# A change to a kernel

A Trainium2 kernel in raw Bass. Each change is traced through the code before it is run; then its result is given, and at the end why.

## The inputs

The reference program's inputs, by name, type and shape:

~~~text
x: float32 [8, 512, 1024]
cond_2048: float32 [8, 1024]
L0_cond_Wq: float32 [16, 512, 32]
L0_cond_Wk: float32 [16, 512, 32]
L0_cond_Wv: float32 [16, 512, 32]
L0_cond_Wo: float32 [512, 512]
L1_cond_coupling: float32 [1024, 1024]
L1_cond_bias: float32 [1024]
~~~

## The kernel

This version passes the check below.

~~~python
import concourse.bass as bass
from concourse import mybir
from contextlib import ExitStack
F32 = mybir.dt.float32
F16 = mybir.dt.float16
I32 = mybir.dt.int32
ALU = mybir.AluOpType
ACT = mybir.ActivationFunctionType
AX = mybir.AxisListType
P = 128
B = 8
T = 512
N = 1024
NC = N // P
KT = T // P
DK = 32
VROW = 2 * DK
COLS = NC * B
BANK = 512
NBANK = 8
HALVES = N // BANK
TILES = BANK // P
MASKED = -1e30
DT, EPS, ALPHA, BETA, CLAMP = 0.01, 0.08, 0.7, 0.8, 20.0
SHIFT = ALPHA / BETA
STAGES = 4
STEPS = T
RISE = DT / 2 * EPS
STEP = [DT / 2, DT / 2, DT, DT / 6]
THIRD = 5592405 / 2 ** 24
G1 = [1 - BETA * RISE, 1.0, 0.0]
G2 = [1 - BETA * RISE * G1[0], -BETA * RISE * G1[1], 1.0]
G3 = [1 - 2 * BETA * RISE * G2[0], -2 * BETA * RISE * G2[1], -2 * BETA * RISE * G2[2]]
P_SUM = [(k == 0) + 2 * G1[k] + 2 * G2[k] + G3[k] for k in range(3)]
Q_SUM = [-DT * RISE * G2[0], 1 - DT * RISE * G2[1], 2 - DT * RISE * G2[2]]
CHUNKS = [(0, 1), (1, 3), (3, 6), (6, 8)]
NCH = len(CHUNKS)
ORDER = [(0, 2), (0, 0), (0, 1), (1, 2), (1, 3), (1, 0), (1, 1), (2, 0), (2, 1), (3, 0), (3, 1), (3, 2),
         (2, 2), (0, 3), (3, 3), (2, 3)]
PARTS = 2
MOVING = 32
PE_STAGES = 2
UNROLLED = 2
TANH_SCALE = 4096.0
COUP_EXP = 14
DRIVE_LOADS = 8
MATRICES = 4
FILLED = MATRICES + 8
STORE_STEPS = 32
def build(nc, x, x_pt, cond, cond_p, wq, wk, wv, wo, coupling_t, bias_p, out_pt):
    ctx = ExitStack()
    with ctx:
        def sb(name, shape, dt=F32):
            return ctx.enter_context(nc.sbuf_tensor(name, shape, dt))
        def sem(name):
            return ctx.enter_context(nc.semaphore(name))
        drive = sb("drive", [P, T + 2, COLS])
        steps = drive[:, 1:1 + T, :]
        drive_cols = drive[:, :, :].rearrange("p t c -> p (t c)")
        coup = sb("coup", [P, NC, PARTS, N], F16)
        tanh_parts = sb("tanh_parts", [P, 2, NC, MOVING], F16)
        xb = sb("xb", [P, KT, N])
        w_qkv = sb("w_qkv", [P, KT, 3 * DK])
        q_aug = sb("q_aug", [P, N])
        k_aug = sb("k_aug", [P, N])
        head_t = sb("head_t", [P, BANK])
        wo_sum = sb("wo_sum", [P, T])
        mask_v = sb("mask_v", [P, N])
        mask_bc = mask_v[0:DK + 1, :]
        v_t = mask_v[VROW:VROW + DK, :]
        v_sb = sb("v_sb", [P, NC, DK])
        probs = sb("probs", [P, 2, N])
        probs_t = sb("probs_t", [P, NC, BANK])
        neg_max = sb("neg_max", [P, NC])
        row_sum = sb("row_sum", [P, NC])
        inv_sum = sb("inv_sum", [P, NC])
        row_scale = sb("row_scale", [P, NC])
        ident = sb("ident", [P, P])
        stack = sb("stack", [P, P // DK, DK])
        stack_sum = sb("stack_sum", [P, DK])
        ones_row = sb("ones_row", [1, P])
        col_max = sb("col_max", [P, NC])
        all_max = sb("all_max", [P, 1])
        top = sb("top", [1, 1])
        power = sb("power", [P, 1])
        inv_power = sb("inv_power", [P, 1])
        coup_scale = sb("coup_scale", [P, 1])
        cond_sb = sb("cond_sb", [P, NC, B])
        bias_sb = sb("bias_sb", [P, NC])
        step_scale = sb("step_scale", [P, STAGES])
        states = iter(range(0, KT * N, COLS))
        def state():
            first = next(states)
            return xb[:, :, :].rearrange("p c n -> p (c n)")[:, first:first + COLS]
        q_st = [state() for s in range(STAGES)]
        q_raw = state()
        half_sum = state()
        tanh_sb = state()
        square = state()
        square0 = state()
        cubic = state()
        base = state()
        z = state()
        z2 = state()
        z3 = state()
        p_st = state()
        p_raw = state()
        bias_b = state()
        drive_b = state()
        drive_p = state()
        g0 = state()
        y = state()
        y_less = state()
        q_share = state()
        rise = [state() for k in (1, 2)]
        q_sum = [state() for k in range(3)]
        p_sum = [state() for k in range(4)]
        z_rest = state()
        ps = ctx.enter_context(nc.psum_tensor("ps", [P, NBANK, BANK], F32))
        score_ps = [ps[:, 0:2, :].rearrange("p a n -> p (a n)"), ps[:, 2:4, :].rearrange("p a n -> p (a n)")]
        turn_ps = [ps[:, 4, :], ps[:, 5, :]]
        head_ps = ps[:, 6, :]
        out_ps = [ps[:, 7, :], ps[:, 6, :]]
        qkv_ps = score_ps[0]
        small_ps = ps[:, 7, :]
        coup_loaded = [sem(f"coup_loaded{c}") for c in range(NC)]
        consts_loaded = sem("consts_loaded")
        wo_loaded = sem("wo_loaded")
        drive_loaded = sem("drive_loaded")
        x_loaded = sem("x_loaded")
        mask_loaded = sem("mask_loaded")
        stored = sem("stored")
        pool_ready = sem("pool_ready")
        stack_ready = sem("stack_ready")
        wo_summed = sem("wo_summed")
        wo_ready = sem("wo_ready")
        maxes_ready = sem("maxes_ready")
        max_turned = sem("max_turned")
        top_ready = sem("top_ready")
        max_spread = sem("max_spread")
        scale_ready = sem("scale_ready")
        coup_high = sem("coup_high")
        coup_low = sem("coup_low")
        setup = sem("setup")
        qkv_done = sem("qkv_done")
        q_ready = sem("q_ready")
        k_ready = sem("k_ready")
        v_copied = sem("v_copied")
        mask_row_ready = sem("mask_row_ready")
        v_turned = sem("v_turned")
        v_ready = sem("v_ready")
        scores_done = sem("scores_done")
        max_ready = sem("max_ready")
        probs_ready = sem("probs_ready")
        turned = [sem("turned0"), sem("turned1")]
        turned_copied = [sem("turned_copied0"), sem("turned_copied1")]
        head_done = sem("head_done")
        head_ready = sem("head_ready")
        inv_ready = sem("inv_ready")
        row_scale_ready = sem("row_scale_ready")
        out_done = sem("out_done")
        out_added = sem("out_added")
        product_done = [sem(f"product_done{j}") for j in range(NCH)]
        half_ready = [sem(f"half_ready{j}") for j in range(NCH)]
        q_next = [sem(f"q_next{j}") for j in range(NCH)]
        tanh_ready = [sem(f"tanh_ready{j}") for j in range(NCH)]
        high_ready = [sem(f"high_ready{j}") for j in range(NCH)]
        parts_ready = [sem(f"parts_ready{j}") for j in range(NCH)]
        square_ready = sem("square_ready")
        cubic_ready = sem("cubic_ready")
        base_ready = sem("base_ready")
        p_ready = sem("p_ready")
        q_share_ready = sem("q_share_ready")
        clipped = sem("clipped")
        square0_ready = sem("square0_ready")
        traced = sem("traced")
        drive_p_ready = sem("drive_p_ready")
        def cols(t, blocks):
            return t[:, B * blocks[0]:B * blocks[1]]
        def by_block(t, blocks):
            return cols(t, blocks).rearrange("p (c b) -> p c b", b=B)
        def product(stage, j, part):
            w = CHUNKS[j][1] - CHUNKS[j][0]
            return ps[:, NCH * (stage % 2) + j, 0:w * MOVING].rearrange(
                "p (c m) -> p c m", m=MOVING)[:, :, B * part:B * (part + 1)]
        def tanh_part(parity, j, part):
            return tanh_parts[:, parity, CHUNKS[j][0]:CHUNKS[j][1], B * part:B * (part + 1)]
        def coup_stage(c):
            first = T - (NC - c) * N // COLS
            return steps[:, first:first + N // COLS, :].rearrange("p t c -> p (t c)")
        def wait_if_any(engine, semaphore, count):
            if not (isinstance(count, int) and count == 0):
                engine.wait_ge(semaphore, count)
        block = ctx.enter_context(nc.Block())
        @block.sync
        def _(sp):
            for i, w in enumerate((wq, wk, wv)):
                sp.dma_start(w_qkv[:, :, DK * i:DK * (i + 1)],
                             w.rearrange("(c p) d -> p c d", p=P)).then_inc(consts_loaded, 16)
            sp.dma_start(cond_sb[:, :, :], cond_p).then_inc(consts_loaded, 16)
            sp.dma_start(bias_sb[:, :], bias_p).then_inc(consts_loaded, 16)
            def load(b):
                wait_if_any(sp, qkv_done, b)
                sp.dma_start(xb[:, :, :], x[bass.ds(b, 1), :, :].rearrange("o (c p) n -> p (o c) n", p=P))\
                  .then_inc(x_loaded, 16)
                wait_if_any(sp, k_ready, b)
                wait_if_any(sp, mask_row_ready, b)
                sp.dma_start(mask_bc[:, :], cond[bass.ds(b, 1), :].broadcast_to([DK + 1, N]))\
                  .then_inc(mask_loaded, 16)
            load(0)
            for c in range(NC):
                sp.dma_start(coup_stage(c), coupling_t[P * c:P * (c + 1), :]).then_inc(coup_loaded[c], 16)
            for i in range(DRIVE_LOADS):
                if i == DRIVE_LOADS - DRIVE_LOADS // 4:
                    sp.wait_ge(coup_high, NC)
                    sp.wait_ge(coup_low, NC)
                s = slice(i * T // DRIVE_LOADS, (i + 1) * T // DRIVE_LOADS)
                sp.dma_start(steps[:, s, :], x_pt[:, s, :]).then_inc(drive_loaded, 16)
            with sp.Fori(1, B) as b:
                load(b)
            with sp.Fori(0, T // STORE_STEPS) as i:
                sp.wait_ge(traced, i * STORE_STEPS + (1 + STORE_STEPS))
                sp.dma_start(out_pt[:, bass.ds(i * STORE_STEPS, STORE_STEPS), :],
                             steps[:, bass.ds(i * STORE_STEPS, STORE_STEPS), :]).then_inc(stored, 16)
            sp.wait_ge(stored, 16 * (T // STORE_STEPS))
        @block.gpsimd
        def _(pool):
            nc.gpsimd.memset(ident[:, :], 0.0).then_inc(pool_ready, 1)
            pool.wait_ge(pool_ready, 1)
            nc.gpsimd.memset(stack[:, :, :], 0.0).then_inc(pool_ready, 1)
            pool.wait_ge(pool_ready, 2)
            nc.gpsimd.affine_select(out=ident[:, :], in_=ident[:, :], compare_op=ALU.not_equal, fill=1.0,
                                    base=0, pattern=[[-1, P]], channel_multiplier=1).then_inc(pool_ready, 1)
            pool.wait_ge(pool_ready, 3)
            nc.gpsimd.affine_select(out=stack[:, :, :], in_=stack[:, :, :], compare_op=ALU.not_equal,
                                    fill=1.0, base=0, pattern=[[-DK, P // DK], [-1, DK]],
                                    channel_multiplier=1).then_inc(pool_ready, 1)
            fills = [(wo_sum[:, :], 0.0), (ones_row[:, :], 1.0), (head_t[:, :], 0.0),
                     (q_aug[:, :], 0.0), (k_aug[:, :], 0.0), (q_aug[DK:DK + 1, :], 1.0),
                     (drive[:, 0, :], 0.0), (drive[:, 1 + T, :], 0.0)]
            for i, (buffer, value) in enumerate(fills):
                pool.wait_ge(pool_ready, 4 + i)
                nc.gpsimd.memset(buffer, value).then_inc(pool_ready, 1)
        @block.scalar
        def _(act):
            act.dma_start(probs[:, :, :].rearrange("p a (c n) -> p (a c) n", n=T),
                          wo.rearrange("(c p) n -> p c n", p=P)).then_inc(wo_loaded, 16)
            def copy_turned(b, t):
                act.wait_ge(turned[1], b * NC + (t + 1))
                q0 = P * (t % TILES)
                if t % TILES == 0:
                    wait_if_any(act, head_done, b * HALVES + t // TILES)
                nc.scalar.activation(probs_t[:, 4:8, q0:q0 + P],
                                     turn_ps[1].rearrange("p (k q) -> p k q", q=P), ACT.Copy)\
                  .then_inc(turned_copied[1], 1)
            def copy_q_v(b):
                act.wait_ge(qkv_done, b + 1)
                nc.scalar.activation(q_aug[0:DK, :], qkv_ps[0:DK, :], ACT.Copy).then_inc(q_ready, 1)
                nc.scalar.activation(v_t[:, :], qkv_ps[2 * DK:3 * DK, :], ACT.Copy).then_inc(v_copied, 1)
            def copy_head(b, half):
                act.wait_ge(head_done, b * HALVES + (half + 1))
                wait_if_any(act, out_done, b * NC + TILES * half)
                nc.scalar.activation(head_t[0:DK, :], head_ps[0:DK, :], ACT.Copy).then_inc(head_ready, 1)
            def attend(b, more):
                for t in range(NC):
                    act.wait_ge(max_ready, b * NC + (t + 1))
                    if t < 2:
                        wait_if_any(act, turned[1], b * NC)
                    else:
                        act.wait_ge(turned[1], b * NC + (t - 1))
                    nc.scalar.activation(probs[:, t % 2, :], score_ps[t % 2], ACT.Exp,
                                         bias=neg_max[:, t:t + 1],
                                         accum_out=row_sum[:, t:t + 1]).then_inc(probs_ready, 1)
                    if t == TILES + 1:
                        copy_head(b, 0)
                    if t >= 1:
                        copy_turned(b, t - 1)
                if more:
                    copy_q_v(b + 1)
                copy_turned(b, NC - 1)
                copy_head(b, 1)
            act.wait_ge(pool_ready, FILLED)
            copy_q_v(0)
            act.wait_ge(scale_ready, 1)
            for c in range(NC):
                nc.scalar.activation(coup[:, c, 0, :], coup_stage(c), ACT.Copy,
                                     scale=coup_scale[:, 0:1]).then_inc(coup_high, 1)
            attend(0, True)
            with act.Fori(1, B - 1) as b:
                attend(b, True)
            attend(B - 1, False)
            def tanh(q, j, count):
                act.wait_ge(q_next[j], count)
                nc.scalar.activation(cols(tanh_sb, CHUNKS[j]), cols(q, CHUNKS[j]), ACT.Tanh)\
                  .then_inc(tanh_ready[j], 1)
            def split_high(parity, j, count):
                act.wait_ge(tanh_ready[j], count)
                nc.scalar.activation(tanh_part(parity, j, 0), by_block(tanh_sb, CHUNKS[j]), ACT.Copy,
                                     scale=TANH_SCALE).then_inc(high_ready[j], 1)
            for j in range(NCH):
                tanh(q_st[0], j, 1)
                split_high(0, j, 1)
            with act.Fori(1, 1 + STAGES * STEPS, STAGES * UNROLLED) as now:
                for u in range(STAGES * UNROLLED):
                    s, parity = u % STAGES, (u + 1) % 2
                    made = act.snap(now + 1)
                    q = q_st[s + 1] if s + 1 < STAGES else q_raw
                    tanh(q, 0, made)
                    tanh(q, 1, made)
                    split_high(parity, 0, made)
                    split_high(parity, 1, made)
                    tanh(q, 2, made)
                    split_high(parity, 2, made)
                    tanh(q, 3, made)
                    if s + 1 < STAGES:
                        nc.scalar.activation(square[:, :], q_st[s + 1][:, :], ACT.Square)\
                          .then_inc(square_ready, 2 if s == 0 else 1)
                    split_high(parity, 3, made)
                    if s == 0:
                        nc.scalar.activation(q_share[:, :], q_st[0][:, :], ACT.Copy, scale=1 - THIRD)\
                          .then_inc(q_share_ready, STAGES)
                    now = made
        @block.tensor
        def _(pe):
            pe.wait_ge(stack_ready, 1)
            pe.wait_ge(wo_loaded, 16)
            wo_rows = probs[:, :, :].rearrange("p a (c n) -> p (a c) n", n=T)
            for c in range(KT):
                last = nc.tensor.matmul(head_ps[0:DK, :], stack_sum[:, :], wo_rows[:, c, :],
                                        start=(c == 0), stop=(c == KT - 1))
            last.then_inc(wo_summed, 1)
            def scores(b, t):
                if t == 1:
                    wait_if_any(pe, probs_ready, b * NC)
                if t >= 2:
                    pe.wait_ge(probs_ready, b * NC + (t - 1))
                for h in range(HALVES):
                    last = nc.tensor.matmul(score_ps[t % 2][:, BANK * h:BANK * (h + 1)],
                                            q_aug[:, P * t:P * (t + 1)], k_aug[:, BANK * h:BANK * (h + 1)],
                                            start=True, stop=True)
                last.then_inc(scores_done, 1)
            def turn(b, t):
                pe.wait_ge(probs_ready, b * NC + (t + 1))
                for h in range(2):
                    if t == 0 and h == 0:
                        pe.wait_ge(v_ready, b + 1)
                    elif t == 0:
                        wait_if_any(pe, turned_copied[h], b * NC)
                    else:
                        pe.wait_ge(turned_copied[h], b * NC + t)
                    for k in range(4):
                        kb = 4 * h + k
                        last = nc.tensor.transpose(turn_ps[h][:, P * k:P * (k + 1)],
                                                   probs[:, t % 2, P * kb:P * (kb + 1)], ident[:, :])
                    last.then_inc(turned[h], 1)
            def head(b, half):
                for h in range(2):
                    pe.wait_ge(turned_copied[h], b * NC + TILES * (half + 1))
                if half == 0:
                    wait_if_any(pe, out_added, b * NC)
                else:
                    pe.wait_ge(out_added, b * NC + TILES)
                for k in range(NC):
                    last = nc.tensor.matmul(head_ps[0:DK, :], v_sb[:, k, :], probs_t[:, k, :],
                                            start=(k == 0), stop=(k == NC - 1))
                last.then_inc(head_done, 1)
            def output(b, t):
                pe.wait_ge(head_ready, b * HALVES + (t // TILES + 1))
                if t % TILES >= 2:
                    pe.wait_ge(out_added, b * NC + (t - 1))
                q0 = P * (t % TILES)
                nc.tensor.matmul(out_ps[t % 2], head_t[:, q0:q0 + P], wo_sum[:, :], start=True, stop=True)\
                  .then_inc(out_done, 1)
            def project(b):
                pe.wait_ge(x_loaded, b * 16 + 16)
                if not isinstance(b, int) or b > 0:
                    pe.wait_ge(probs_ready, b * NC - 1)
                for h in range(HALVES):
                    for c in range(KT):
                        last = nc.tensor.matmul(qkv_ps[0:3 * DK, BANK * h:BANK * (h + 1)], w_qkv[:, c, :],
                                                xb[:, c, BANK * h:BANK * (h + 1)],
                                                start=(c == 0), stop=(c == KT - 1))
                last.then_inc(qkv_done, 1)
            def attend(b, more):
                pe.wait_ge(v_copied, b + 1)
                wait_if_any(pe, turned_copied[0], b * NC)
                pe.wait_ge(q_ready, b + 1)
                pe.wait_ge(k_ready, b + 1)
                pe.wait_ge(mask_row_ready, b + 1)
                scores(b, 0)
                for c in range(NC):
                    last = nc.tensor.transpose(turn_ps[0][:, DK * c:DK * (c + 1)],
                                               v_t[:, P * c:P * (c + 1)],
                                               ident[VROW:VROW + DK, VROW:VROW + DK])
                last.then_inc(v_turned, 1)
                for t in range(1, NC):
                    scores(b, t)
                    if t == TILES + 1:
                        head(b, 0)
                    turn(b, t - 1)
                    if t > TILES + 1:
                        output(b, t - TILES - 2)
                if more:
                    project(b + 1)
                turn(b, NC - 1)
                for t in range(2, TILES):
                    output(b, t)
                head(b, 1)
                for t in range(TILES, NC):
                    output(b, t)
            pe.wait_ge(consts_loaded, 16 * 5)
            project(0)
            pe.wait_ge(maxes_ready, 2)
            pe.wait_ge(pool_ready, FILLED)
            nc.tensor.transpose(small_ps[0:1, 0:P], all_max[:, :], ident[:, :]).then_inc(max_turned, 1)
            pe.wait_ge(top_ready, 1)
            nc.tensor.matmul(small_ps[:, 0:1], ones_row[:, :], top[:, :], start=True, stop=True)\
              .then_inc(max_spread, 1)
            pe.wait_ge(wo_ready, 1)
            attend(0, True)
            with pe.Fori(1, B - 1) as b:
                attend(b, True)
            attend(B - 1, False)
            with pe.Fori(1, 1 + STAGES * STEPS, PE_STAGES) as now:
                for s in range(PE_STAGES):
                    begun = [False] * NCH
                    seen = [False] * NCH
                    left = [NCH] * NCH
                    for place, (kj, j) in enumerate(ORDER):
                        if not seen[kj]:
                            pe.wait_ge(parts_ready[kj], now)
                            seen[kj] = True
                        left[j] -= 1
                        n0, n1 = CHUNKS[j]
                        for n in range(n0, n1):
                            col = MOVING * (n - n0)
                            for k in range(*CHUNKS[kj]):
                                for part in range(PARTS):
                                    last = nc.tensor.matmul(
                                        ps[:, NCH * (s % 2) + j, col:col + MOVING],
                                        coup[:, k, part, P * n:P * (n + 1)],
                                        tanh_parts[:, s % 2, k, :],
                                        start=not begun[j],
                                        stop=(left[j] == 0 and k == CHUNKS[kj][1] - 1 and part == PARTS - 1),
                                        skip_group_check=True)
                                    begun[j] = True
                        if left[j] == 0:
                            last.then_inc(product_done[j], 1)
                        if place == len(ORDER) // 2:
                            after = pe.snap(now + 1)
                    now = after
        @block.vector
        def _(dve):
            V = nc.vector
            def axpy(out, a, factor, c, op1=ALU.add):
                return V.scalar_tensor_tensor(out=out, in0=a, scalar=factor, in1=c, op0=ALU.mult, op1=op1)
            dve.wait_ge(pool_ready, MATRICES)
            V.tensor_reduce(stack_sum[:, :], stack[:, :, :].rearrange("p i d -> p d i"), AX.X, ALU.add)\
             .then_inc(stack_ready, 1)
            dve.wait_ge(wo_summed, 1)
            dve.wait_ge(pool_ready, MATRICES + 1)
            V.tensor_copy(wo_sum[0:DK, :], head_ps[0:DK, :]).then_inc(wo_ready, 1)
            def row_max(b, t):
                dve.wait_ge(scores_done, b * NC + (t + 1))
                V.tensor_reduce(neg_max[:, t:t + 1], score_ps[t % 2], AX.X, ALU.max, negate=True)\
                 .then_inc(max_ready, 1)
            def copy_turned_low(b, t):
                dve.wait_ge(turned[0], b * NC + (t + 1))
                q0 = P * (t % TILES)
                if t % TILES == 0:
                    wait_if_any(dve, head_done, b * HALVES + t // TILES)
                V.tensor_copy(probs_t[:, 0:4, q0:q0 + P], turn_ps[0].rearrange("p (k q) -> p k q", q=P))\
                 .then_inc(turned_copied[0], 1)
            def scale_rows(b, half):
                r = slice(TILES * half, TILES * (half + 1))
                dve.wait_ge(probs_ready, b * NC + TILES * (half + 1))
                V.reciprocal(inv_sum[:, r], row_sum[:, r]).then_inc(inv_ready, 1)
                dve.wait_ge(inv_ready, b * HALVES + (half + 1))
                V.tensor_tensor(row_scale[:, r].rearrange("p (c o) -> p c o", o=1),
                                inv_sum[:, r].rearrange("p (c o) -> p c o", o=1),
                                cond_sb[:, r, bass.ds(b, 1)], ALU.mult).then_inc(row_scale_ready, 1)
            def add_output(b, t):
                dve.wait_ge(out_done, b * NC + (t + 1))
                dve.wait_ge(row_scale_ready, b * HALVES + (t // TILES + 1))
                column = steps[:, :, bass.ds(b + B * t, 1)].rearrange("p t o -> p (t o)")
                axpy(column, out_ps[t % 2], row_scale[:, t:t + 1], column).then_inc(out_added, 1)
            dve.wait_ge(consts_loaded, 16 * 5)
            dve.wait_ge(pool_ready, FILLED)
            def scale_k(b):
                dve.wait_ge(qkv_done, b + 1)
                dve.wait_ge(mask_loaded, b * 16 + 16)
                axpy(k_aug[0:DK, :], qkv_ps[DK:2 * DK, :], DK ** -0.5, mask_bc[0:DK, :], ALU.mult)\
                    .then_inc(k_ready, 1)
                V.tensor_scalar(k_aug[DK:DK + 1, :], mask_bc[DK:DK + 1, :], -MASKED, MASKED, ALU.mult, ALU.add)\
                 .then_inc(mask_row_ready, 1)
            def attend(b, more):
                dve.wait_ge(v_turned, b + 1)
                V.tensor_copy(v_sb[:, :, :].rearrange("p c d -> p (c d)"), turn_ps[0][:, 0:NC * DK])\
                 .then_inc(v_ready, 1)
                for t in range(NC):
                    row_max(b, t)
                    if t >= 1:
                        copy_turned_low(b, t - 1)
                    if t == TILES + 1:
                        scale_rows(b, 0)
                    if t > TILES + 1:
                        if isinstance(b, int) and b == 0:
                            dve.wait_ge(drive_loaded, 16 * DRIVE_LOADS)
                        add_output(b, t - TILES - 2)
                if more:
                    scale_k(b + 1)
                copy_turned_low(b, NC - 1)
                for t in range(2, TILES):
                    add_output(b, t)
                scale_rows(b, 1)
                for t in range(TILES, NC):
                    add_output(b, t)
            for c in range(NC):
                dve.wait_ge(coup_loaded[c], 16)
                last = V.tensor_reduce(col_max[:, c:c + 1], coup_stage(c), AX.X, ALU.max,
                                       apply_absolute_value=True)
            last.then_inc(maxes_ready, 1)
            dve.wait_ge(maxes_ready, 1)
            V.tensor_reduce(all_max[:, :], col_max[:, :], AX.X, ALU.max).then_inc(maxes_ready, 1)
            scale_k(0)
            dve.wait_ge(max_turned, 1)
            V.tensor_reduce(top[:, :], small_ps[0:1, 0:P], AX.X, ALU.max).then_inc(top_ready, 1)
            dve.wait_ge(max_spread, 1)
            V.tensor_scalar(all_max[:, :], small_ps[:, 0:1], 2.0 ** -100, 2.0 ** 100, ALU.max, ALU.min)\
             .then_inc(setup, 1)
            dve.wait_ge(setup, 1)
            V.tensor_scalar(power[:, :].bitcast(I32), all_max[:, :].bitcast(I32), 0x7f800000, None,
                            ALU.bitwise_and).then_inc(setup, 1)
            dve.wait_ge(setup, 2)
            V.reciprocal(inv_power[:, :], power[:, :]).then_inc(setup, 1)
            dve.wait_ge(setup, 3)
            V.tensor_scalar(coup_scale[:, :], inv_power[:, :], 2.0 ** COUP_EXP, None, ALU.mult)\
             .then_inc(scale_ready, 1)
            for s in range(STAGES):
                last = V.tensor_scalar(step_scale[:, s:s + 1], power[:, :], 2.0 ** -COUP_EXP,
                                       STEP[s] / TANH_SCALE, ALU.mult, ALU.mult)
            last.then_inc(setup, 1)
            dve.wait_ge(scale_ready, 1)
            for c in range(NC):
                dve.wait_ge(coup_high, c + 1)
                V.scalar_tensor_tensor(out=coup[:, c, 1, :], in0=coup_stage(c), scalar=coup_scale[:, 0:1],
                                       in1=coup[:, c, 0, :], op0=ALU.mult, op1=ALU.subtract)\
                 .then_inc(coup_low, 1)
            attend(0, True)
            with dve.Fori(1, B - 1) as b:
                attend(b, True)
            attend(B - 1, False)
            V.memset(tanh_parts[:, :, :, :], 0.0)
            V.tensor_copy(q_st[0][:, :], cond_sb[:, :, :].rearrange("p c b -> p (c b)"))
            V.tensor_scalar(p_st[:, :], cond_sb[:, :, :].rearrange("p c b -> p (c b)"), -SHIFT, None, ALU.add)
            V.memset(z[:, :], 0.0).then_inc(setup, 1)
            dve.wait_ge(setup, 5)
            for c in range(NC):
                last = V.tensor_scalar(cols(bias_b, (c, c + 1)), cols(z, (c, c + 1)), bias_sb[:, c:c + 1],
                                       -SHIFT, ALU.add, ALU.add)
            last.then_inc(setup, 1)
            dve.wait_ge(setup, 6)
            for j in range(NCH):
                V.engine_nop().then_inc(q_next[j], 1)
            V.tensor_tensor(drive_b[:, :], steps[:, 0, :], bias_b[:, :], ALU.add).then_inc(setup, 1)
            dve.wait_ge(setup, 7)
            V.tensor_tensor(drive_p[:, :], drive_b[:, :], p_st[:, :], ALU.subtract)\
             .then_inc(drive_p_ready, 1)
            def add_high(s, j, now):
                if j == 0:
                    dve.wait_ge(base_ready, now)
                dve.wait_ge(product_done[j], now)
                axpy(by_block(half_sum, CHUNKS[j]), product(s, j, 0), step_scale[:, s:s + 1],
                     by_block(base, CHUNKS[j])).then_inc(half_ready[j], 1)
            def add_low(s, j, now):
                dve.wait_ge(half_ready[j], now)
                out = q_st[s + 1] if s + 1 < STAGES else q_raw
                axpy(by_block(out, CHUNKS[j]), product(s, j, 1), step_scale[:, s:s + 1],
                     by_block(half_sum, CHUNKS[j])).then_inc(q_next[j], 1)
            def split_low(parity, j, made):
                dve.wait_ge(high_ready[j], made)
                axpy(tanh_part(parity, j, 1), by_block(tanh_sb, CHUNKS[j]), TANH_SCALE,
                     tanh_part(parity, j, 0), ALU.subtract).then_inc(parts_ready[j], 1)
            def cubic_of(stage, count):
                dve.wait_ge(square_ready if stage else square0_ready, count)
                V.scalar_tensor_tensor(out=cubic[:, :], in0=(square if stage else square0)[:, :], scalar=-3.0,
                                       in1=q_st[stage][:, :], op0=ALU.add, op1=ALU.mult)\
                 .then_inc(cubic_ready, 1)
            def base_of(stage, made):
                dve.wait_ge(cubic_ready, made)
                axpy(base[:, :], cubic[:, :], -STEP[stage] / 3, [z, z2, z3, z][stage][:, :])\
                    .then_inc(base_ready, 1)
            def z_of_first():
                axpy(z[:, :], drive_p[:, :], DT / 2, q_st[0][:, :])
            def z_of_second():
                axpy(z2[:, :], g0[:, :], -DT / 2 * RISE, z[:, :])
            def y_of():
                axpy(y[:, :], drive_p[:, :], DT, q_st[0][:, :])
            def y_less_g0():
                axpy(y_less[:, :], g0[:, :], -DT * RISE * G1[0], y[:, :])
            def z_of_third():
                axpy(z3[:, :], rise[0][:, :], -DT * RISE * G1[1], y_less[:, :])
            def rise_of(stage):
                V.tensor_tensor(rise[stage - 1][:, :], q_st[stage][:, :], q_st[0][:, :], ALU.subtract)
            def q_sum_g0():
                axpy(q_sum[0][:, :], g0[:, :], Q_SUM[0] / (DT / 2), drive_p[:, :])
            def q_sum_r1():
                axpy(q_sum[1][:, :], q_sum[0][:, :], DT / 2 / Q_SUM[1], rise[0][:, :])
            def q_sum_r2():
                axpy(q_sum[2][:, :], rise[1][:, :], Q_SUM[2] / Q_SUM[1], q_sum[1][:, :])
            def z_without_last(now):
                dve.wait_ge(q_share_ready, now)
                axpy(z_rest[:, :], q_sum[2][:, :], THIRD * Q_SUM[1], q_share[:, :])
            def z_of_last(made):
                dve.wait_ge(q_next[NCH - 1], made)
                axpy(z[:, :], q_st[3][:, :], THIRD, z_rest[:, :])
            def g0_of():
                axpy(g0[:, :], p_st[:, :], -BETA, q_st[0][:, :])
            def p_sum_g0():
                axpy(p_sum[0][:, :], g0[:, :], P_SUM[0], q_st[0][:, :], ALU.subtract)
            def p_sum_r(k):
                axpy(p_sum[k][:, :], rise[k - 1][:, :], P_SUM[k], p_sum[k - 1][:, :])
            def p_sum_q3():
                V.tensor_tensor(p_sum[3][:, :], p_sum[2][:, :], q_st[3][:, :], ALU.add)
            def p_next():
                axpy(p_raw[:, :], p_sum[3][:, :], DT / 6 * EPS, p_st[:, :])
            def clip_p():
                V.tensor_scalar(p_st[:, :], p_raw[:, :], -CLAMP - SHIFT, CLAMP - SHIFT, ALU.max, ALU.min)\
                 .then_inc(p_ready, STAGES)
            def look_ahead(at):
                V.tensor_tensor(drive_b[:, :], drive_cols[:, bass.ds(at, COLS)], bias_b[:, :], ALU.add)
            def drive_less_p(now):
                dve.wait_ge(p_ready, now)
                V.tensor_tensor(drive_p[:, :], drive_b[:, :], p_st[:, :], ALU.subtract)
            def clip_q(made):
                dve.wait_ge(q_next[NCH - 1], made)
                V.tensor_scalar(q_st[0][:, :], q_raw[:, :], -CLAMP, CLAMP, ALU.max, ALU.min)\
                 .then_inc(clipped, 1)
            def square_of_clipped(steps_done):
                dve.wait_ge(clipped, steps_done)
                V.tensor_tensor(square0[:, :], q_st[0][:, :], q_st[0][:, :], ALU.mult)\
                 .then_inc(square0_ready, 1)
            def trace(at):
                at = drive_cols[:, bass.ds(at, COLS)]
                V.tensor_tensor(at, at, q_st[0][:, :], ALU.add).then_inc(traced, 1)
            dve.wait_ge(drive_p_ready, 1)
            z_of_first()
            V.tensor_tensor(square0[:, :], q_st[0][:, :], q_st[0][:, :], ALU.mult).then_inc(setup, 1)
            for j in range(NCH):
                split_low(0, j, 1)
            dve.wait_ge(setup, 8)
            V.scalar_tensor_tensor(out=cubic[:, :], in0=square0[:, :], scalar=-3.0, in1=q_st[0][:, :],
                                   op0=ALU.add, op1=ALU.mult).then_inc(cubic_ready, 1)
            base_of(0, 1)
            def stage(s, now):
                parity = (s + 1) % 2
                if s == 2:
                    rise_of(2)
                if s == 3:
                    p_sum_q3()
                add_high(s, 0, now)
                add_high(s, 1, now)
                add_low(s, 0, now)
                add_low(s, 1, now)
                if s == 0:
                    g0_of()
                    y_of()
                if s == 1:
                    rise_of(1)
                    p_sum_g0()
                if s == 2:
                    q_sum_r2()
                    p_sum_r(2)
                if s == 3:
                    p_next()
                    look_ahead((now + STAGES) * (COLS // STAGES))
                made = after(now)
                add_high(s, 2, now)
                split_low(parity, 0, made)
                split_low(parity, 1, made)
                add_low(s, 2, now)
                add_high(s, 3, now)
                if s == 0:
                    z_of_second()
                if s == 1:
                    z_of_third()
                if s == 2:
                    z_without_last(now)
                if s == 3:
                    clip_p()
                    steps_done = steps_until(now)
                add_low(s, 3, now)
                if s == 0:
                    y_less_g0()
                if s == 1:
                    q_sum_r1()
                if s == 2:
                    trace((now - 3) * (COLS // STAGES))
                if s == 3:
                    drive_less_p(now)
                    clip_q(made)
                split_low(parity, 2, made)
                if s == 0:
                    q_sum_g0()
                if s == 1:
                    p_sum_r(1)
                if s == 2:
                    z_of_last(made)
                if s == 3:
                    square_of_clipped(steps_done)
                    z_of_first()
                    split_low(parity, 3, made)
                    cubic_of(0, steps_done)
                else:
                    cubic_of(s + 1, made)
                    split_low(parity, 3, made)
                base_of((s + 1) % STAGES, made)
                return made
            def after(now):
                return now + 1 if isinstance(now, int) else dve.snap(now + 1)
            def steps_until(now):
                return now // STAGES if isinstance(now, int) else dve.snap(now >> 2)
            order = [(s + 1) % STAGES for s in range(STAGES)] * UNROLLED
            stage(0, 1)
            with dve.Fori(2, 2 + STAGES * (STEPS - UNROLLED), STAGES * UNROLLED) as now:
                for s in order:
                    now = stage(s, now)
            now = 2 + STAGES * (STEPS - UNROLLED)
            for s in order[:-1]:
                now = stage(s, now)
            trace(STEPS * COLS)
def kernel(x, cond_2048, L0_cond_Wq, L0_cond_Wk, L0_cond_Wv, L0_cond_Wo, L1_cond_coupling, L1_cond_bias):
    import numpy as np
    import concourse.bacc as bacc
    from concourse.bass_utils import run_bass_kernel_spmd
    x, cond, coupling, bias = (np.asarray(a) for a in (x, cond_2048, L1_cond_coupling, L1_cond_bias))
    arrays = {
        "x": x,
        "x_pt": x.reshape(B, T, NC, P).transpose(3, 1, 2, 0).reshape(P, T, COLS),
        "cond": cond,
        "cond_p": cond.reshape(B, NC, P).transpose(2, 1, 0),
        "wq": np.asarray(L0_cond_Wq)[1],
        "wk": np.asarray(L0_cond_Wk)[1],
        "wv": np.asarray(L0_cond_Wv)[1],
        "wo": np.asarray(L0_cond_Wo),
        "coupling_t": coupling.T,
        "bias_p": bias.reshape(NC, P).T,
    }
    arrays = {k: np.ascontiguousarray(a) for k, a in arrays.items()}
    nc = bacc.Bacc("TRN2", target_bir_lowering=False, num_devices=1,
                   dynamic_dma_scratch_size=1024)
    args = [nc.dram_tensor(f"in_{k}", a.shape, mybir.dt.from_np(a.dtype), kind="ExternalInput").ap()
            for k, a in arrays.items()]
    out = nc.dram_tensor("out_pt", (P, T, COLS), F32, kind="ExternalOutput").ap()
    build(nc, *args, out)
    r = run_bass_kernel_spmd(nc, [{f"in_{k}": a for k, a in arrays.items()}], core_ids=[0])
    got = np.asarray(r.results[0]["out_pt"])
    return np.ascontiguousarray(got.reshape(P, T, NC, B).transpose(3, 1, 2, 0).reshape(B, T, N))
~~~

## The check

Each version is built for the chip and then run in the instruction-level simulator with its race detector on. The run must end, and the outputs must be finite and agree with the reference within bounds. A version can fail by a data race, a semaphore race, a deadlock, NaN or inf, wrong values, a read of memory that it has not written, or a refusal by the build. The simulator fills memory that was never written with NaN and refuses most reads of bytes that still belong to an earlier tile. The race detector takes semaphore waits and drains, with what follows from them, as order. Queue order serves between TensorE's matmuls and transposes, except in the row-tile case below; on another engine it does not order a compute instruction's write after an earlier compute instruction's read, whatever the distance. It also counts as data races, when nothing orders them, two engines on one PSUM bank and 32-partition quadrant, reads included; two matmuls from different row tiles of one tiling mode into one bank and quadrant; and two Pool instructions in which different Q7 cores both read or both write the same 16 partitions, the cores being counted from each operand's start partition. A wait on an engine's compute instruction covers its earlier compute instructions. Most reads of SBUF or PSUM bytes last written under another tensor's name are refused, padding included.

## Change 1, to the kernel above

~~~diff
--- before.py
+++ after.py
@@ -33,12 +33,13 @@
 G3 = [1 - 2 * BETA * RISE * G2[0], -2 * BETA * RISE * G2[1], -2 * BETA * RISE * G2[2]]
 P_SUM = [(k == 0) + 2 * G1[k] + 2 * G2[k] + G3[k] for k in range(3)]
 Q_SUM = [-DT * RISE * G2[0], 1 - DT * RISE * G2[1], 2 - DT * RISE * G2[2]]
-CHUNKS = [(0, 1), (1, 3), (3, 6), (6, 8)]
+CHUNKS = [(0, 3), (3, 8)]
 NCH = len(CHUNKS)
-ORDER = [(0, 2), (0, 0), (0, 1), (1, 2), (1, 3), (1, 0), (1, 1), (2, 0), (2, 1), (3, 0), (3, 1), (3, 2),
-         (2, 2), (0, 3), (3, 3), (2, 3)]
+ORDER = [(0, 0), (0, 1), (1, 0), (1, 1)]
 PARTS = 2
-MOVING = 32
+SQ = 32
+STRIPS = P // SQ
+ROWS = PARTS * B
 PE_STAGES = 2
 UNROLLED = 2
 TANH_SCALE = 4096.0
@@ -57,8 +58,9 @@
         drive = sb("drive", [P, T + 2, COLS])
         steps = drive[:, 1:1 + T, :]
         drive_cols = drive[:, :, :].rearrange("p t c -> p (t c)")
-        coup = sb("coup", [P, NC, PARTS, N], F16)
-        tanh_parts = sb("tanh_parts", [P, 2, NC, MOVING], F16)
+        coup = sb("coup", [P, NC, PARTS, STRIPS, NC, SQ], F16)
+        tanh_parts = sb("tanh_parts", [P, 2, NC, ROWS], F16)
+        turned_sums = sb("turned_sums", [P, NC, SQ])
         xb = sb("xb", [P, KT, N])
         w_qkv = sb("w_qkv", [P, KT, 3 * DK])
         q_aug = sb("q_aug", [P, N])
@@ -161,6 +163,7 @@
         out_done = sem("out_done")
         out_added = sem("out_added")
         product_done = [sem(f"product_done{j}") for j in range(NCH)]
+        product_turned = [sem(f"product_turned{j}") for j in range(NCH)]
         half_ready = [sem(f"half_ready{j}") for j in range(NCH)]
         q_next = [sem(f"q_next{j}") for j in range(NCH)]
         tanh_ready = [sem(f"tanh_ready{j}") for j in range(NCH)]
@@ -179,15 +182,18 @@
             return t[:, B * blocks[0]:B * blocks[1]]
         def by_block(t, blocks):
             return cols(t, blocks).rearrange("p (c b) -> p c b", b=B)
-        def product(stage, j, part):
+        def product(stage, j):
             w = CHUNKS[j][1] - CHUNKS[j][0]
-            return ps[:, NCH * (stage % 2) + j, 0:w * MOVING].rearrange(
-                "p (c m) -> p c m", m=MOVING)[:, :, B * part:B * (part + 1)]
+            return ps[:, NCH * (stage % 2) + j, 0:w * SQ]
+        def turned_sum(j, part):
+            return turned_sums[:, CHUNKS[j][0]:CHUNKS[j][1], B * part:B * (part + 1)]
         def tanh_part(parity, j, part):
             return tanh_parts[:, parity, CHUNKS[j][0]:CHUNKS[j][1], B * part:B * (part + 1)]
         def coup_stage(c):
             first = T - (NC - c) * N // COLS
             return steps[:, first:first + N // COLS, :].rearrange("p t c -> p (t c)")
+        def coup_strip(c, g):
+            return coup_stage(c).rearrange("p (c g i) -> p g c i", g=STRIPS, i=SQ)[:, g, :, :]
         def wait_if_any(engine, semaphore, count):
             if not (isinstance(count, int) and count == 0):
                 engine.wait_ge(semaphore, count)
@@ -283,8 +289,10 @@
             copy_q_v(0)
             act.wait_ge(scale_ready, 1)
             for c in range(NC):
-                nc.scalar.activation(coup[:, c, 0, :], coup_stage(c), ACT.Copy,
-                                     scale=coup_scale[:, 0:1]).then_inc(coup_high, 1)
+                for g in range(STRIPS):
+                    last = nc.scalar.activation(coup[:, c, 0, g, :, :], coup_strip(c, g), ACT.Copy,
+                                                scale=coup_scale[:, 0:1])
+                last.then_inc(coup_high, 1)
             attend(0, True)
             with act.Fori(1, B - 1) as b:
                 attend(b, True)
@@ -305,17 +313,12 @@
                     s, parity = u % STAGES, (u + 1) % 2
                     made = act.snap(now + 1)
                     q = q_st[s + 1] if s + 1 < STAGES else q_raw
-                    tanh(q, 0, made)
-                    tanh(q, 1, made)
-                    split_high(parity, 0, made)
-                    split_high(parity, 1, made)
-                    tanh(q, 2, made)
-                    split_high(parity, 2, made)
-                    tanh(q, 3, made)
+                    for j in range(NCH):
+                        tanh(q, j, made)
+                        split_high(parity, j, made)
                     if s + 1 < STAGES:
                         nc.scalar.activation(square[:, :], q_st[s + 1][:, :], ACT.Square)\
                           .then_inc(square_ready, 2 if s == 0 else 1)
-                    split_high(parity, 3, made)
                     if s == 0:
                         nc.scalar.activation(q_share[:, :], q_st[0][:, :], ACT.Copy, scale=1 - THIRD)\
                           .then_inc(q_share_ready, STAGES)
@@ -432,18 +435,17 @@
                             seen[kj] = True
                         left[j] -= 1
                         n0, n1 = CHUNKS[j]
-                        for n in range(n0, n1):
-                            col = MOVING * (n - n0)
-                            for k in range(*CHUNKS[kj]):
-                                for part in range(PARTS):
+                        for k in range(*CHUNKS[kj]):
+                            for part in range(PARTS):
+                                for g in range(STRIPS):
                                     last = nc.tensor.matmul(
-                                        ps[:, NCH * (s % 2) + j, col:col + MOVING],
-                                        coup[:, k, part, P * n:P * (n + 1)],
+                                        product(s, j)[SQ * g:SQ * g + ROWS, :],
                                         tanh_parts[:, s % 2, k, :],
+                                        coup[:, k, part, g, n0:n1, :].rearrange("p c i -> p (c i)"),
                                         start=not begun[j],
                                         stop=(left[j] == 0 and k == CHUNKS[kj][1] - 1 and part == PARTS - 1),
-                                        skip_group_check=True)
-                                    begun[j] = True
+                                        tile_position=(0, SQ * g), skip_group_check=True)
+                                begun[j] = True
                         if left[j] == 0:
                             last.then_inc(product_done[j], 1)
                         if place == len(ORDER) // 2:
@@ -543,14 +545,16 @@
             dve.wait_ge(scale_ready, 1)
             for c in range(NC):
                 dve.wait_ge(coup_high, c + 1)
-                V.scalar_tensor_tensor(out=coup[:, c, 1, :], in0=coup_stage(c), scalar=coup_scale[:, 0:1],
-                                       in1=coup[:, c, 0, :], op0=ALU.mult, op1=ALU.subtract)\
-                 .then_inc(coup_low, 1)
+                for g in range(STRIPS):
+                    last = V.scalar_tensor_tensor(out=coup[:, c, 1, g, :, :], in0=coup_strip(c, g),
+                                                  scalar=coup_scale[:, 0:1], in1=coup[:, c, 0, g, :, :],
+                                                  op0=ALU.mult, op1=ALU.subtract)
+                last.then_inc(coup_low, 1)
             attend(0, True)
             with dve.Fori(1, B - 1) as b:
                 attend(b, True)
             attend(B - 1, False)
-            V.memset(tanh_parts[:, :, :, :], 0.0)
+            V.memset(ps[:, 0:2 * NCH, :].rearrange("p a n -> p (a n)"), 0.0)
             V.tensor_copy(q_st[0][:, :], cond_sb[:, :, :].rearrange("p c b -> p (c b)"))
             V.tensor_scalar(p_st[:, :], cond_sb[:, :, :].rearrange("p c b -> p (c b)"), -SHIFT, None, ALU.add)
             V.memset(z[:, :], 0.0).then_inc(setup, 1)
@@ -566,16 +570,20 @@
             dve.wait_ge(setup, 7)
             V.tensor_tensor(drive_p[:, :], drive_b[:, :], p_st[:, :], ALU.subtract)\
              .then_inc(drive_p_ready, 1)
+            def turn_product(s, j, now):
+                dve.wait_ge(product_done[j], now)
+                V.transpose(turned_sums[:, CHUNKS[j][0]:CHUNKS[j][1], :].rearrange("p c r -> p (c r)"),
+                            product(s, j)).then_inc(product_turned[j], 1)
             def add_high(s, j, now):
                 if j == 0:
                     dve.wait_ge(base_ready, now)
-                dve.wait_ge(product_done[j], now)
-                axpy(by_block(half_sum, CHUNKS[j]), product(s, j, 0), step_scale[:, s:s + 1],
+                dve.wait_ge(product_turned[j], now)
+                axpy(by_block(half_sum, CHUNKS[j]), turned_sum(j, 0), step_scale[:, s:s + 1],
                      by_block(base, CHUNKS[j])).then_inc(half_ready[j], 1)
             def add_low(s, j, now):
                 dve.wait_ge(half_ready[j], now)
                 out = q_st[s + 1] if s + 1 < STAGES else q_raw
-                axpy(by_block(out, CHUNKS[j]), product(s, j, 1), step_scale[:, s:s + 1],
+                axpy(by_block(out, CHUNKS[j]), turned_sum(j, 1), step_scale[:, s:s + 1],
                      by_block(half_sum, CHUNKS[j])).then_inc(q_next[j], 1)
             def split_low(parity, j, made):
                 dve.wait_ge(high_ready[j], made)
@@ -654,52 +662,50 @@
             base_of(0, 1)
             def stage(s, now):
                 parity = (s + 1) % 2
+                made = after(now)
                 if s == 2:
                     rise_of(2)
                 if s == 3:
                     p_sum_q3()
+                turn_product(s, 0, now)
                 add_high(s, 0, now)
+                add_low(s, 0, now)
+                if s == 0:
+                    g0_of()
+                if s == 1:
+                    rise_of(1)
+                if s == 2:
+                    q_sum_r2()
+                if s == 3:
+                    p_next()
+                turn_product(s, 1, now)
+                if s == 0:
+                    y_of()
+                if s == 1:
+                    p_sum_g0()
+                if s == 2:
+                    p_sum_r(2)
+                if s == 3:
+                    look_ahead((now + STAGES) * (COLS // STAGES))
+                    steps_done = steps_until(now)
                 add_high(s, 1, now)
-                add_low(s, 0, now)
+                if s == 2:
+                    z_without_last(now)
+                split_low(parity, 0, made)
                 add_low(s, 1, now)
                 if s == 0:
-                    g0_of()
-                    y_of()
-                if s == 1:
-                    rise_of(1)
-                    p_sum_g0()
-                if s == 2:
-                    q_sum_r2()
-                    p_sum_r(2)
-                if s == 3:
-                    p_next()
-                    look_ahead((now + STAGES) * (COLS // STAGES))
-                made = after(now)
-                add_high(s, 2, now)
-                split_low(parity, 0, made)
-                split_low(parity, 1, made)
-                add_low(s, 2, now)
-                add_high(s, 3, now)
-                if s == 0:
                     z_of_second()
+                    y_less_g0()
                 if s == 1:
                     z_of_third()
-                if s == 2:
-                    z_without_last(now)
-                if s == 3:
-                    clip_p()
-                    steps_done = steps_until(now)
-                add_low(s, 3, now)
-                if s == 0:
-                    y_less_g0()
-                if s == 1:
                     q_sum_r1()
                 if s == 2:
                     trace((now - 3) * (COLS // STAGES))
                 if s == 3:
+                    clip_p()
                     drive_less_p(now)
                     clip_q(made)
-                split_low(parity, 2, made)
+                split_low(parity, 1, made)
                 if s == 0:
                     q_sum_g0()
                 if s == 1:
@@ -709,11 +715,9 @@
                 if s == 3:
                     square_of_clipped(steps_done)
                     z_of_first()
-                    split_low(parity, 3, made)
                     cubic_of(0, steps_done)
                 else:
                     cubic_of(s + 1, made)
-                    split_low(parity, 3, made)
                 base_of((s + 1) % STAGES, made)
                 return made
             def after(now):
~~~

### Trace

1. Hunks in diff order.
   - Constants: `CHUNKS` becomes (0,3),(3,8), so NCH=2; `ORDER` has four entries; SQ=32, STRIPS=4, ROWS=16.
   - Buffers: `coup` is reshaped, `tanh_parts` narrows to 16 columns, and `turned_sums` [128,8,32] fp32 is new.
   - Semaphores: `product_turned[j]` is added.
   - Helpers: `product` takes a whole bank slice; `turned_sum` and `coup_strip` are new.
   - ACT: four strip copies per c; the loop becomes tanh/split per chunk, then square.
   - PE: tanh is stationary, coup is moving, with column tiles at 32g.
   - DVE: four strip subtracts; a memset of PSUM banks 0-3 replaces that of `tanh_parts`; `turn_product` is new; `stage` is reordered.

2. Does it fit? In bytes per partition: drive 131584, coup 32768, tanh_parts 512, turned_sums 1024, xb 16384, w_qkv 1536, q_aug+k_aug 8192, head_t+wo_sum 4096, mask_v 4096, v_sb 1024, probs 8192, probs_t 16384. These come to 225792. The four row statistics add 128, ident/stack/stack_sum/ones_row 1664, col_max 32, five small scalars 20, cond 256, bias 32, step_scale 16, giving 227940. With 32-byte padding it is 228096. The Trainium skill's SBUF page gives 224 KiB = 229376 active; less the 1024 scratch that is 228352. It fits narrowly under that padding. Semaphores fall in number, as six per-chunk lists shrink from 4 to 2 and one list of 2 is added.

3. Does the index algebra hold? `coup_strip` views column n = 128c+32g+i as [g,c,i], and `coup[:, k, part, g, n0:n1, :]` is contiguous: 96 or 160 fp16 columns. The matmul gives partition 32g+r, column 32(c-n0)+i, summed over all k and both parts. r is 8·part+b of tanh. The 32×32 block transpose moves it to partition 32g+i, column 32(c-n0)+r. `turned_sum(j, part)` then reads r in 8·part..8·part+8, and partition 32g+i with block c is exactly neuron 128c+32g+i. Widths 96 and 160 are multiples of 32. The values match the old pairing.

4. Are the matmul operands legal? K=128, M=16, fp16 on both sides, output fp32 in one bank, at starts 0/32/64/96 agreeing with `tile_position=(0, SQ * g)`. All use row tile 0, so the different-row-tile bank rule does not arise. For j=0, k=0, part=0, g=0..3 each carries start=True, because `begun[j] = True` follows the g loop. The Trainium skill's PSUM page says such a start clears bits per bank and written quadrant, so strip 1's start cannot harm strip 0's sum. Part 1 and later k accumulate.

5. Who writes rows 16..31 of each quadrant, which the transpose reads? `V.memset(ps[:, 0:2 * NCH, :]...)` writes zero over 2048 fp32 columns, banks 0-3, in the same tensor `ps`. Matmuls name only 16 rows, so the rest stays zero and lands in columns 16..31 of `turned_sums`, never used. Could the memset meet ACT's Exp on banks 0-3? `scale_rows(7,1)` waited `probs_ready` >= 64, all Exps; the score matmuls were covered by `scores_done`; the last attend has no project. The first PE matmul waits `parts_ready[0]` >= 1, incremented after the memset on DVE. No access remains beside it.

6. Does the removed `tanh_parts` memset leave unwritten bytes? All 16 columns are written: 0..7 by `split_high`, 8..15 by `split_low`, over c 0..3 and 3..8. PE waits `parts_ready[kj]`, and the low split waited `high_ready`. Setup counts stay: step_scale 4, z memset 5, bias 6, drive_b 7, square0 8.

7. PSUM banks in the loop. At now=1, s=0 uses banks 0,1; now=2 uses 2,3; now=3 returns to 0,1. Can PE at now=3 write bank 1 while DVE reads it from now=1? PE waits `parts_ready[0]` >= 3, which `split_low` makes in DVE's stage now=2, after `turn_product(0,1)` of now=1. Bank 0 closes likewise, and the last stages repeat the parity. `product_done[0]` rises on the g=3 matmul of (1,0); the Trainium skill's TensorE page says matmuls complete in program order, so strips 0-2 are included.

8. `turned_sums` reuse. The transpose of chunk 0 at now=2 overwrites what `add_low` read at now=1. `product_done[0]` >= 2 needs PE to have seen `parts_ready[1]` >= 2, made by `split_low(parity, 1, made)` after both `add_low` calls. The write after read is therefore ordered through PE. The reads follow `dve.wait_ge(product_turned[j], now)`, a proper own-engine wait.

9. DVE stage 0 after reordering.
   - `g0_of` precedes the chunk 1 transpose; `z_of_second` reads g0 after `add_high(s,1)` waited `product_turned[1]`, which covers it.
   - `y_of` falls after that transpose, so that wait misses it; `y_less_g0` comes after `add_low(s,1)` waited `half_ready[1]`, which covers `add_high` and y.
   - base is rewritten after `cubic_ready`, beyond both readers.

10. Stage 1: `rise_of(1)` is covered for `z_of_third` and `q_sum_r1`; `p_sum_g0` is covered by `half_ready[1]` before `p_sum_r(1)`. Stage 2: `rise_of(2)` opens the stage without a wait, reading q_st[2]; the previous `split_low(parity,1)` waited `high_ready[1]`, which ACT raises only after `q_next[1]`. `q_sum_r2` precedes the chunk 1 transpose, so `z_without_last` after `add_high(s,1)` is ordered. `z_of_last` waits `q_next[1]`, beyond z_rest.

11. Stage 3: does `clip_p` overwrite p_st while `p_next` reads it? `p_next` precedes the chunk 1 transpose and `product_turned[1]` covers it. `drive_less_p` waits `p_ready` (4 at now=4), with drive_b covered by `half_ready[1]`. `clip_q` waits `q_next[1]`; ACT's q_share read of q_st[0] was settled by `q_share_ready` in stage 2. `z_of_first` runs after the `clipped` wait, which covers drive_p too; `base_of(0)` waits `cubic_ready`, beyond z.

12. Hang or count fault? DVE at now: chunk 0 transpose, add, `q_next[0]`; ACT then does tanh and split 0 and raises `high_ready[0]`; DVE waits for it only after `add_high(s,1)`, which needs just current PE work. ACT's tanh 1 needs `q_next[1]`, which follows. square follows both tanh waits; `square_ready` totals 2,3,4 then 6 meet made 2,3,4,6. The tanh_sb overwrite follows `q_next[j]`, after DVE's earlier `split_low`. PE's `left` starts at 2 and reaches 0 at (1,0) and (1,1); `after` is snapped at place 2. No cycle appears.

13. Setup strips: `last.then_inc(coup_high, 1)` covers four ACT copies, and `coup_low` four subtracts, so the drive loads over the staging rows still wait for all readers. Strip input [128,8,32] and output are equal shapes.

14. Forecast: nothing found breaks order or values. The riskiest new access is the transpose overwriting `turned_sums`, closed by `dve.wait_ge(product_done[j], now)` with PE's wait on `parts_ready[1]`. Residual risk lies in the narrow space and in fp32 acceptance by the block transpose, on which the Trainium skill does not say. A pass is expected.

Verdict before the run: it passes the check (chance of passing: 77 in 100).

### Result

The version passed the check. It also gave the right result on a Trainium2 chip.

## Why change 1 passed

A near version failed with a data race:

~~~text
RaceCondition: Single-core race (core 0)
READ(xb) without proper synchronization with prior op WRITE(xb) which is DVE instruction #381, but this READ is only synchronized with DVE instructions through #380.
Prior Instruction I-1876 : DVE TensorTensor wait:S[p_ready]>=R[DVE_tmp_1821] out=[dt.float32@xb_set+1152:[[4096, 128], [1, 64]]] in=[dt.float32@xb_set+1088:[[4096, 128], [1, 64]], dt.float32@xb_set+896:[[4096, 128], [1, 64]]] op=AluOpType.subtract 
[cut]
~~~

From that version to this one:

~~~diff
--- before.py
+++ after.py
@@ -704,6 +704,6 @@
                 if s == 3:
                     clip_p()
+                    drive_less_p(now)
                     clip_q(made)
-                    drive_less_p(now)
                 split_low(parity, 1, made)
                 if s == 0:
~~~

A place easily broken is the end of stage 3, where the change moves `clip_p()` next to `drive_less_p(now)` and `clip_q(made)`. `z_of_first()` reads `drive_p` and has no wait of its own. The last wait before it is `dve.wait_ge(clipped, steps_done)` in `square_of_clipped`. That wait covers `clip_q` and the DVE instructions before it, so `drive_less_p(now)` must stand before `clip_q(made)`, as it does here.

The near version had the two swapped. Its message names as prior write a subtract waiting on `p_ready`, with output at offset 1152. In units of 64 that is slot 18, `drive_p`; its inputs 1088 and 896 are slots 17 and 14, `drive_b` and `p_st`. This is `drive_less_p`, DVE instruction #381. The read is synchronized only through #380, which is likely `clip_q`. The message does not print the reader; it is likely `z_of_first`.

The rule comes from the check: a wait on an engine's compute instruction covers its earlier compute instructions, and DVE queue order alone does not order this pair. The Trainium skill's VectorE page says that AWS's compiler treats a same-engine read after write as needing a semaphore.

The new transpose is also ordered, by `product_done` and `product_turned`.

The trace in hindsight. The forecast was right. Step 11 decided it: "`z_of_first` runs after the `clipped` wait, which covers drive_p too" names exactly the order that the near version lacked. The space sum recounts to 227940 bytes, 228096 padded, against 228352. The counts 2, 3, 4, then 6 for `square_ready` also recount correctly. Step 14 ranked the overwrite of `turned_sums` as riskiest; the near run shows that the `drive_p` order was fragile too. Its two doubts, the narrow space and fp32 acceptance by the block transpose, are settled by the result, on the chip as well as in the simulator.

To carry over. When instructions on the Vector engine are reordered around an instruction whose semaphore a later wait uses, check that every write which the readers after that wait need still stands before the signalling instruction, or has a wait of its own.
